# A change to a kernel

A Trainium2 kernel in raw Bass. Each change is traced through the code before it is run; then its result is given, and at the end why.

## The kernel

This version passes the check below. Parts that the changes do not touch are left out, as marked.

~~~python
import struct
from contextlib import ExitStack
import concourse.bass as bass
from concourse import mybir
class Steps:
    def __init__(self, eng, sem):
        self.eng, self.sem, self.count = eng, sem, 0
    def done(self, instruction):
        self.add(instruction)
        self.wait()
    def add(self, instruction):
        instruction.then_inc(self.sem, 1)
# ... lines 13 to 21 left out
    left, parts = struct.unpack("f", struct.pack("f", value))[0], []
# ... lines 23 to 31 left out
def lm_tower_kernel(nc, x, pos_table, nest_table, seg_table, tok_w, w_qkv, w_out, b_out, proj,
# ... lines 33 to 41 left out
    B, S = x.shape
    P = 128
    D = tok_w.shape[1]
    SEQS = B
    TILES = B * S // P
    HEADS, DH = 8, 64
    HC = HEADS // 2
    HD = HEADS * DH
    NNEST, NSEG = nest_table.shape[0], seg_table.shape[0]
    E = w_gate.shape[1]
# ... lines 52 to 54 left out
    TOP = 2
    LN_EPS, D_EPS, TOP_EPS = 1e-5, 1e-4, 0.01
    SLOT = 32
    PARTS = 3
    D_EPS_PARTS = bf16_parts(D_EPS, PARTS)
    TR = SLOT * PARTS
# ... lines 61 to 66 left out
    DX = D + E
    WEIGHT_AT, SECOND_AT, PLACE_AT = D + E, D + E + 1, D + E + 2
# ... lines 69 to 75 stand in the diff
    RING = 6
    GROUPS = -(-FTILES // RING)
    DIGITS = RING + 2
    assert DIGITS * E_BITS <= 24
    EARLY_SEQS = L1 - 2
# ... lines 81 to 85 left out
    SUMMED = 2 * EARLY_SEQS
# ... lines 87 to 91 left out
    def live(n, count=SEQS):
        return not isinstance(n, int) or 0 <= n < count
# ... lines 94 to 109 left out
        def __init__(self, eng, body, groups=None, known=None):
# ... lines 111 to 124 left out
    def slot_tiles(eng, body, groups=None, loops=SUMMED_BY // RING - EARLY // RING):
# ... lines 126 to 137 left out
    with ctx:
        def sb(name, shape, dt=f32):
            return ctx.enter_context(nc.sbuf_tensor(name, shape, dt))
        def pb(name, shape):
            return ctx.enter_context(nc.psum_tensor(name, shape, f32))
        def sem(name):
            return ctx.enter_context(nc.semaphore(name))
        ident = sb("ident", [P, P])
        before = sb("before", [P, P], bf16)
        ones = sb("ones", [P, P], bf16)
        part_ones = sb("part_ones", [TR, P], bf16)
        eps_parts = sb("eps_parts", [TR, HC], bf16)
        token_at = sb("token_at", [P, TILES - SUMMED, P])
# ... lines 151 to 154 left out
        centre = sb("centre", [P, P])
        minus_one = sb("minus_one", [P, 2])
        top_eps = sb("top_eps", [P, 2])
        one = sb("one", [P, 2])
# ... lines 159 to 163 left out
        token_id = sb("token_id", [P, TILES])
        tile_id = sb("tile_id", [P, FTILES])
        pad_rows = sb("pad_rows", [P, E, ROW])
        empty_rows = sb("empty_rows", [P, EMPTIES, ROW])
        tok_rows = sb("tok_rows", [P, 3, D])
        pos_rows = sb("pos_rows", [P, 2, D])
        nest_rows = sb("nest_rows", [TR, D])
        seg_rows = sb("seg_rows", [TR, D])
        bias_rows = sb("bias_rows", [TR, D])
        proj_diag = sb("proj_diag", [P, P])
        qkv_rows = sb("qkv_rows", [P, 3 * HC, D])
        out_rows = sb("out_rows", [P, HD])
        gate_w = sb("gate_w", [P, E])
        gate_b = sb("gate_b", [P, E])
        gate_c = sb("gate_c", [P, E])
        bias_col = sb("bias_col", [P, 1])
        bias_cols = sb("bias_cols", [P, P])
# ... lines 181 to 184 left out
        rows_T = sb("rows_T", [P, 2 * P + 2 * TR])
        proj_T = sb("proj_T", [P, P])
        out_w = sb("out_w", [P, HC, DX])
        pos_bias = sb("pos_bias", [P, 2, DX])
        table = sb("table", [TR, DX], bf16)
        bias_table = sb("bias_table", [TR, D], bf16)
# ... lines 191 to 206 stand in the diff
        segments = sb("segments", [B, S], bf16)
        row_of = sb("row_of", [TR, 2 * (HALF * S + P)], bf16)
        one_hot = sb("one_hot", [TR, HOTS, P + S], bf16)
        change = sb("change", [TR, 2, S], bf16)
# ... lines 211 to 226 left out
        rows = sb("rows", [P, 3, 2, ROW])
# ... lines 228 to 278 left out
        y_sum = sb("y_sum", [P, TOP, SUMMED, D])
# ... lines 280 to 285 left out
        joined_to = sb("joined_to", [P, JOINED])
# ... lines 287 to 292 stand in the diff
        ps_qT = pb("ps_qT", [P, HD])
        ps_out = pb("ps_out", [P, 2, HD])
        ps_oy = pb("ps_oy", [P, HD])
        ps_ln = pb("ps_ln", [P, HD])
        ps_ctx = ps_qT[:, 0:HC * (DH + 1)].rearrange("p (c d) -> p c d", c=HC)
# ... lines 298 to 304 left out
        ids_dram = nc.dram_tensor("ids_dram", [2, 2, B, P], bf16)
# ... lines 306 to 308 left out
        s_tok_w = sem("token_weights_in")
        s_tok_c = sem("token_weights_centred")
        s_emb_w = sem("embedding_weights_in")
        s_att_w = sem("attention_weights_in")
        s_bias_w = sem("out_bias_in")
        s_gate_w = sem("gate_weights_in")
        s_gate_p, s_gate_c = sem("gate_weights_centred"), sem("centred_gate_weights_ready")
        s_bias_cols = sem("out_bias_spread")
        s_ffn_w = sem("ffn_weights_in")
        s_zero = sem("rows_zeroed")
        s_ident = sem("ident_made")
        s_const = sem("constants_made")
# ... lines 321 to 323 left out
        s_ids_out = sem("ids_in_dram")
        s_row_head, s_row = sem("first_rows_in"), sem("rows_in")
# ... lines 326 to 332 stand in the diff
        s_tab, s_tab_hi = sem("qkv_tables_done"), sem("qkv_table_highs")
        s_tab_out = sem("qkv_tables_split")
        s_idle = sem("idle_operand_made")
        s_tab_one, s_tab_mid, s_tab_two = sem("qkv_table_rests"), sem("qkv_table_mids"), sem("qkv_table_last_rests")
        s_out_T, s_out_w = sem("out_weights_transposed"), sem("out_weights_ready")
# ... lines 338 to 385 left out
        s_tot = sem("last_totals_ready")
# ... lines 387 to 393 stand in the diff
            eng.dma_start(slots_dram[bass.ds(at, P), :], pad_rows[:, e, :]).then_inc(s_pad, 16)
# ... lines 395 to 397 left out
        y_at = [y_dram[k * B * S:(k + 1) * B * S, :].rearrange("(p t) d -> p t d", p=P) for k in range(TOP)]
        out_at = out.rearrange("b (j p) d -> j p b d", j=2, p=P)
        def write(eng, first, last, src):
            eng.dma_start(out_at[first // B, :, first % B:first % B + last - first, :], src).then_inc(s_out, 16)
        def read_sum(eng, n):
# ... lines 403 to 408 left out
            for k in range(TOP):
                eng.dma_start(y_sum[:, k, at, :], y_at[k][:, at, :]).then_inc(s_read[c], 16)
# ... lines 411 to 413 left out
        def zero_last(eng):
            for k in range(TOP):
                eng.dma_start(y_at[k][:, SUMMED:TILES, :], y_last[:, 0, :, :]).then_inc(s_y_zero, 16)
        def read_last(eng, k):
            landed(eng, PLACED)
            eng.wait_ge(s_sum, Y_LAST)
            for c in range(Y_LAST):
                at = slice(c * Y_TILES, c * Y_TILES + Y_TILES)
                eng.dma_start(y_last[:, k, at, :], y_at[k][:, SUMMED + c * Y_TILES:SUMMED + c * Y_TILES + Y_TILES, :])\
                    .then_inc(s_back[c], 16)
        def write_last(eng, c):
            eng.wait_ge(s_tot, c + 1)
            first = SUMMED + c * Y_TILES
# ... lines 427 to 446 stand in the diff
            sp.wait_ge(s_ids, 2)
            sp.dma_start(ids_dram[0, :, :, :].rearrange("j b s -> b j s"),
                         nesting[:, :].rearrange("b (j s) -> b j s", j=2)).then_inc(s_ids_out, 16)
            sp.wait_ge(s_ids_out, 32)
# ... lines 451 to 460 stand in the diff
                .then_inc(s_ffn_w, 16)
            sp.dma_start(w2_all[:, :, FC * D:], b_two.rearrange("(o e) d -> o e d", o=1).to_broadcast([P, E, D]))\
# ... lines 463 to 508 left out
        def _(pool):
            step = Steps(pool, s_pool)
            nc.gpsimd.memset(nest_rows[:, :], 0.0)
            nc.gpsimd.memset(seg_rows[:, :], 0.0)
            nc.gpsimd.memset(bias_rows[:, :], 0.0)
            nc.gpsimd.memset(proj_diag[:, :], 0.0).then_inc(s_zero, 1)
            step.done(nc.gpsimd.memset(ident[:, :], 0.0))
            nc.gpsimd.affine_select(out=ident[:, :], in_=ident[:, :], compare_op=ALU.not_equal, fill=1.0, base=0,
                                    pattern=[[-1, P]], channel_multiplier=1).then_inc(s_ident, 1)
# ... lines 518 to 527 left out
            nc.gpsimd.affine_select(out=centre[:, :], in_=centre[:, :], compare_op=ALU.not_equal, fill=1.0 - 1.0 / D,
                                    base=0, pattern=[[-1, P]], channel_multiplier=1).then_inc(s_ident, 1)
            for j in range(2):
                at = j * (HALF * S + P)
                nc.gpsimd.memset(row_of[:, at:at + P], -1.0).then_inc(s_row_gap, 1)
            for r in range(PARTS):
                step.done(nc.gpsimd.iota(table_id[SLOT * r:SLOT * r + SLOT, :], [[0, 1]], base=0, channel_multiplier=1,
                                         allow_small_or_imprecise_dtypes=True))
# ... lines 536 to 550 left out
            nc.gpsimd.iota(expert_id[:, :], [[1, E]], base=0, channel_multiplier=0,
                           allow_small_or_imprecise_dtypes=True)
            nc.gpsimd.iota(expert_at[:, :], [[CAP, E + 1]], base=0, channel_multiplier=0,
                           allow_small_or_imprecise_dtypes=True)
            nc.gpsimd.iota(next_row[:, :], [[CAP, E]], base=0, channel_multiplier=0,
# ... lines 556 to 568 stand in the diff
                nc.gpsimd.iota(pad_rows[:, :, PLACE_AT:ROW], [[P, E], [0, E]], base=CHOICES, channel_multiplier=1,
                               allow_small_or_imprecise_dtypes=True)
                nc.gpsimd.iota(empty_rows[:, :, PLACE_AT:ROW], [[P, EMPTIES], [0, E]], base=CHOICES + E * P,
                               channel_multiplier=1, allow_small_or_imprecise_dtypes=True).then_inc(s_pads, 1)
# ... lines 573 to 614 left out
            def scatter(p, a, first=0, last=2 * TOP, changed=None):
# ... lines 616 to 623 left out
                for j, k in [(n // TOP, n % TOP) for n in range(first, last)]:
                    nc.gpsimd.indirect_dma_start(
                        slots_dram[:, :], bass.IndirectOffsetOnAxis(row_id[:, place_of(p, a), j, k:k + 1], 0),
                        rows[:, place_of(p, a), j, :], None)\
                        .then_inc(s_late[a] if p >= EARLY_SEQS else s_slots[a], 16)
            def sequence(p, a, half):
                if live(p - 3):
                    weigh(p - 3, 1 - a)
# ... lines 632 to 643 stand in the diff
                    return
# ... lines 645 to 670 left out
        @block.scalar
# ... lines 672 to 684 stand in the diff
            def table_low(n):
                act.wait_ge(s_tab_two, n + 1)
                nc.scalar.activation(qkv_table[0:SLOT, n, :], rest_two[:, n, :], ACT.Copy).then_inc(s_tab_out, 1)
# ... lines 688 to 719 stand in the diff
                    .then_inc(s_kp, 1)
            def v_copy(t, p, b, a):
# ... lines 722 to 724 left out
                nc.scalar.activation(v_ones[:, a, :, 0:DH], ps_v[:, :].rearrange("p (h d) -> p h d", h=HEADS),
                                     ACT.Copy, scale=rstd[:, b, a:a + 1]).then_inc(s_vo, 1)
            def qT_exp(t, a):
                act.wait_ge(s_qT, t + 1)
                wait(act, s_o, t - 1)
                nc.scalar.activation(qT[:, a, :, :], ps_qT[:, :], ACT.Exp).then_inc(s_qTr, 1)
            def context_copy(t, a):
                act.wait_ge(s_c, t + 1)
                nc.scalar.activation(context[0:DH, a, :, 0, :], ps_ctx[0:DH], ACT.Copy)
                nc.scalar.activation(context[DH:P, a, :, 1, :], ps_ctx[DH:P], ACT.Copy).then_inc(s_cr, 1)
            def oT_copy(t, a):
                act.wait_ge(s_oT, t + 1)
                nc.scalar.activation(oT[:, a, :, :], ps_oy[:, :], ACT.Copy).then_inc(s_oTr, 1)
            def y_copy(t):
                act.wait_ge(s_y, t + 1)
                nc.scalar.activation(h[:, t, :], ps_oy[:, 0:DX], ACT.Copy).then_inc(s_h2, 1)
# ... lines 741 to 759 left out
            def slot_tile(n, a, i, experts):
                if live(n + 1, FTILES):
                    act.wait_ge(s_sT, n + 2)
                    nc.scalar.activation(sT[:, (a + 1) % 2, :], ps_slot[:, 0:P], ACT.Copy).then_inc(s_sTr, 1)
# ... lines 764 to 778 left out
            def sequence(p, a, half):
                for j in range(2):
                    t = 2 * p + j
                    if live(p):
                        context_copy(t, j)
# ... lines 784 to 790 stand in the diff
                        early.until(0)
# ... lines 792 to 802 stand in the diff
                    if live(t - 1, TILES):
                        y_copy(t - 1)
                    if t == TILES - 2:
                        act.wait_ge(s_b1, 1)
                        nc.scalar.activation(b1_T[:, :], ps_b1, ACT.Copy).then_inc(s_b1r, 1)
# ... lines 808 to 833 left out
        def _(dve):
            step = Steps(dve, s_vec)
            nc.vector.memset(idle[:, :], 0.0).then_inc(s_idle, 1)
            step.done(nc.vector.memset(zeros[:, :], 0.0))
            dve.wait_ge(s_tok, 16)
            step.done(nc.vector.tensor_scalar(other[:, :], tokens[:, :], 39990, None, ALU.is_gt))
# ... lines 840 to 864 stand in the diff
                    .then_inc(s_tab_one, 1)
            def last_rest_of_qkv(n):
# ... lines 867 to 886 stand in the diff
                nc.vector.tensor_scalar(one_hot[:, p % HOTS, :], row_of[:, at:at + P + S], table_id[:, 0:1], None,
                                        ALU.is_equal).then_inc(s_hot, 1)
            def embedding_stats(t):
                dve.wait_ge(s_emb, t + 1)
                nc.vector.bn_stats(stats[:, t % 2, :], ps_ln[:, 0:D]).then_inc(s_st, 1)
# ... lines 892 to 896 left out
            def moments_of(a, st, first, out_sem):
                for j in range(2):
                    last = nc.vector.bn_aggr(moments[:, a, first + j, :], st[:, j, :])
                last.then_inc(out_sem, 1)
# ... lines 901 to 1140 left out
            def spread_out(n, expert):
# ... lines 1142 to 1146 left out
                nc.vector.tensor_scalar(spread[i], token_at[:, :, :], to, None, ALU.is_equal).then_inc(s_spread, 1)
# ... lines 1148 to 1155 left out
            def even(p, a):
                t = 2 * p
                more, q_more, choice = live(t + 1, TILES), live(t + 2, TILES), live(p - 3)
                if more:
                    k_found = head_max(t + 1, ps_k, 1, s_k)
                    step.until(k_found)
# ... lines 1162 to 1167 stand in the diff
                    step.until(q_found)
                    q_found = scale_q_max(t + 2, 0)
# ... lines 1170 to 1181 left out
                    listed = tiles_up(listed)
                if choice:
# ... lines 1184 to 1190 stand in the diff
                    listed = tiles_counted(listed)
                if live(p):
# ... lines 1193 to 1254 left out
                    divide(t, 1)
# ... lines 1256 to 1263 stand in the diff
                    dve.wait_ge(s_groups, 1)
                    early.load()
                    dve.wait_ge(s_ffn_w, 16 * FFN_DMAS)
# ... lines 1267 to 1273 stand in the diff
            early.until(2)
# ... lines 1275 to 1350 left out
        def _(pe):
            pe.wait_ge(s_idle, 1)
            for _ in range(IDLE):
                nc.tensor.matmul(ps_oy[:, :], idle[:, 0:P], idle[:, :], start=True, stop=True)
            pe.wait_ge(s_ident, 1)
            pe.wait_ge(s_emb_w, 16 * EMB_DMAS)
            idn = ident[:, :]
            for a in range(2):
# ... lines 1359 to 1427 stand in the diff
                                 stop=(t % B == B - 1), skip_group_check=True).then_inc(s_emb, 1)
            def product(n, ps, t, a, j, out_sem):
                if t == B:
                    position_product(n, 1, ps[:, :], False)
                last = t % B == B - 1
                nc.tensor.matmul(ps[:, :], change[:, a, j * P:j * P + P], qkv_table[:, n, :], start=False, stop=last, skip_group_check=True)\
                    .then_inc(out_sem, 1)
            def q_product(t, p, a, j):
                pe.wait_ge(s_change, p + 1)
                wait(pe, s_qs, t)
                if t == 0:
                    pe.wait_ge(s_tab_out, 1)
                product(0, ps_q, t, a, j, s_q)
            def k_product(t, a, j):
                wait(pe, s_ks, t)
                if t == 0:
                    pe.wait_ge(s_tab_out, 2)
                product(1, ps_k, t, a, j, s_k)
            def v_product(t, a, j):
                wait(pe, s_vo, t)
                if t == 0:
                    pe.wait_ge(s_tab_out, 3)
                product(2, ps_v, t, a, j, s_v)
            def q_transpose(t, a):
                pe.wait_ge(s_qs, t + 1)
                if t == 0:
                    pe.wait_ge(s_out_w, 2)
                wait(pe, s_cr, t)
                if t % 2 == 1:
                    wait(pe, s_rankr, t // 2 - 2)
                for c in range(HC):
                    last = nc.tensor.transpose(ps_qT[:, c * P:c * P + P], q_prime[:, a, c * P:c * P + P], idn)
                last.then_inc(s_qT, 1)
            def context_product(t, a):
# ... lines 1462 to 1467 left out
                                            v_ones[:, a, n, :], start=True, stop=True)
# ... lines 1469 to 1474 stand in the diff
                pe.wait_ge(s_cr, t + 1)
                for c in range(HC):
                    at = c % 2 * 2 * (DH + 1)
                    last = nc.tensor.matmul(ps_out[:, c // 2, at:at + 2 * (DH + 1)], qT[:, a, c, :],
# ... lines 1479 to 1495 left out
            def rank_product(p):
                pe.wait_ge(s_mask, p + 1)
                pe.wait_ge(s_cr, min(2 * (p + 3) + 1, TILES))
# ... lines 1499 to 1503 left out
                nc.tensor.matmul(ranks[:, 2 * E:3 * E], ones[:, :], mask[:, 1, :], start=False, stop=True)\
                    .then_inc(s_rank, 1)
            def sequence(p, a, half):
                for j in range(2):
# ... lines 1508 to 1515 stand in the diff
                        v_product(t + 2, 1 - a, j)
                    if j == 0 and live(p - 3):
# ... lines 1518 to 1531 stand in the diff
                        b1_transpose()
                    if t == TILES - 1:
                        early.until(0)
                    if live(t - 1, TILES):
                        y_product(t - 1, 1 - j)
            def b1_transpose():
                pe.wait_ge(s_b1_w, 16)
                pe.wait_ge(s_qs, TILES)
                nc.tensor.transpose(ps_b1, b1_rows[:, :], ident[0:E * FC, 0:E * FC]).then_inc(s_b1, 1)
            def slot_tile(n, a, i, experts):
                if live(n + 1, FTILES):
                    b = (a + 1) % RING
                    if isinstance(n, int) and n == -1:
                        pe.wait_ge(s_st, TILES)
                    pe.wait_ge(s_slot[b], 16 * (i + 1 if b == a + 1 else i + 2))
                    wait(pe, s_sTr, n + 1)
                    nc.tensor.transpose(ps_slot[:, 0:P], slot_rows[:, b, 0:D], idn).then_inc(s_sT, 1)
# ... lines 1549 to 1617 left out
~~~

## The check

Each version is built for the chip and then run in the instruction-level simulator with its race detector on. The run must end, and the outputs must be finite and agree with the reference within bounds. A version can fail by a data race, a semaphore race, a deadlock, NaN or inf, wrong values, a read of memory that it has not written, or a refusal by the build. The simulator fills memory that was never written with NaN and refuses most reads of bytes that still belong to an earlier tile. The race detector takes semaphore waits and drains, with what follows from them, as order. Queue order serves between TensorE's matmuls and transposes, except in the row-tile case below; on another engine it does not order a compute instruction's write after an earlier compute instruction's read, whatever the distance. It also counts as data races, when nothing orders them, two engines on one PSUM bank and 32-partition quadrant, reads included; two matmuls from different row tiles of one tiling mode into one bank and quadrant; and two Pool instructions in which different Q7 cores both read or both write the same 16 partitions, the cores being counted from each operand's start partition. A wait on an engine's compute instruction covers its earlier compute instructions. Most reads of SBUF or PSUM bytes last written under another tensor's name are refused, padding included.

## Change 1, to the kernel above

~~~diff
--- before.py
+++ after.py
@@ -69,7 +69,7 @@
     ROW = PLACE_AT + E
     HOTS = 4
     PLACES = CHOICES + E * P + EMPTIES * P
-    IDLE = 20
+    IDLE = 10
     HALF = SEQS // 2
     L1 = SEQS - 2
     HEAD_SEQS = 2
@@ -191,16 +191,16 @@
         tok_sum = sb("tok_sum", [P, 3])
         tok_mean = sb("tok_mean", [P, 3])
         tok_c = sb("tok_c", [P, 3, D])
+        table_sum = sb("table_sum", [TR, DX])
         zT = sb("zT", [P, TR + 2 * P])
         w_in = sb("w_in", [P, 3, HD])
         qkv_table = sb("qkv_table", [TR, 3, HD], bf16)
         idle = sb("idle", [P, HD], bf16)
         tokens = sb("tokens", [B, S], i32)
         zeros = sb("zeros", [B, S])
-        fall = sb("fall", [B, S])
+        rise = sb("rise", [B, S])
         other = sb("other", [B, S])
         depth = sb("depth", [B, S])
-        ceiling = sb("ceiling", [B, S])
         nesting = sb("nesting", [B, S], bf16)
         seg_count = sb("seg_count", [B, S], i32)
         seg_int = sb("seg_int", [B, S], i32)
@@ -287,6 +287,8 @@
         rest = y_sum[0:2 * SLOT, :, :, :].rearrange("p k t d -> p (k t d)")[:, 0:6 * HD]
         rest_one = rest[0:2 * SLOT, 0:3 * HD].rearrange("p (n c) -> p n c", n=3)
         rest_two = rest[0:SLOT, 3 * HD:6 * HD].rearrange("p (n c) -> p n c", n=3)
+        small = y_sum[0:TR, :, :, :].rearrange("p k t d -> p (k t d)")[:, 6 * HD:6 * HD + 3 * DX]
+        small_one, small_two, nothing = [small[:, n * DX:n * DX + DX] for n in range(3)]
         ps_q = pb("ps_q", [P, HD])
         ps_k = pb("ps_k", [P, HD])
         ps_v = pb("ps_v", [P, HD])
@@ -326,7 +328,10 @@
         s_t1 = sem("setup_transposed")
         s_t1c = sem("setup_copied")
         s_wT = sem("weight_products")
-        s_wTc = sem("tables_split")
+        s_table_sum, s_table_in = sem("table_sum_done"), sem("table_sum_copied")
+        s_table, s_bias_parts = sem("table_split"), sem("out_bias_split")
+        s_pos, s_pos_in = sem("position_rows_done"), sem("position_rows_ready")
+        s_out_rows = sem("out_weights_in")
         s_zT = sem("centred_tables_done")
         s_zTc = sem("centred_tables_copied")
         s_w_in = sem("input_weights_ready")
@@ -387,7 +392,7 @@
         s_turn = sem("turns_to_place")
         s_out = sem("out_written")
         block = ctx.enter_context(nc.Block())
-        EMB_DMAS, ATT_DMAS, FFN_DMAS, GATE_DMAS = 7, 4, E + 2, 3
+        EMB_DMAS, ATT_DMAS, FFN_DMAS, GATE_DMAS = 3, 3, E + 2, 3
         def pad(eng, e):
             eng.wait_ge(s_pad_at, 1)
             at = eng.value_load(pad_at[0:1, e:e + 1], min_val=0, max_val=EMPTY - P)
@@ -427,20 +432,24 @@
             write(eng, first, first + Y_TILES, y_last[:, 0, c * Y_TILES:c * Y_TILES + Y_TILES, :])
         def place_of(p, a):
             return 2 if p == SEQS - 1 else a
-        def load_tables(eng, r):
-            eng.dma_start(nest_rows[SLOT * r:SLOT * r + NNEST, :], nest_table[:, :]).then_inc(s_emb_w, 16)
-            eng.dma_start(seg_rows[SLOT * r + NNEST:SLOT * r + NNEST + NSEG, :], seg_table[:, :]).then_inc(s_emb_w, 16)
+        def all_parts(rows, first, count):
+            return rows[:, :].rearrange("(r o) d -> r o d", r=PARTS)[:, first:first + count, :]
+        def to_all_parts(table, count):
+            return table.rearrange("(r n) d -> r n d", r=1).to_broadcast([PARTS, count, D])
         @block.sync
         def _(sp):
             sp.dma_start(tokens[:, :], x[:, :]).then_inc(s_tok, 16)
             sp.dma_start(tok_rows[:, :, :], tok_w.rearrange("(a p) h -> p a h", p=P)).then_inc(s_tok_w, 16)
             sp.dma_start(pos_rows[:, :, :], pos_table[0:S, :].rearrange("(a p) h -> p a h", p=P)).then_inc(s_emb_w, 16)
             sp.wait_ge(s_zero, 1)
-            load_tables(sp, 0)
-            load_tables(sp, 1)
-            for r in range(PARTS):
-                sp.dma_start(bias_rows[SLOT * r:SLOT * r + 1, :], b_out.rearrange("(o d) -> o d", o=1))\
-                    .then_inc(s_bias_w, 16)
+            sp.dma_start(all_parts(nest_rows, 0, NNEST), to_all_parts(nest_table[:, :], NNEST)).then_inc(s_emb_w, 16)
+            sp.dma_start(all_parts(seg_rows, NNEST, NSEG), to_all_parts(seg_table[:, :], NSEG)).then_inc(s_emb_w, 16)
+            sp.dma_start(all_parts(bias_rows, 0, 1), to_all_parts(b_out.rearrange("(o d) -> o d", o=1), 1))\
+                .then_inc(s_bias_w, 16)
+            sp.dma_start(gate_w[:, :], w_gate[:, :]).then_inc(s_gate_w, 16)
+            sp.dma_start(gate_b[:, :], b_gate.rearrange("(o d) -> o d", o=1).to_broadcast([P, E])).then_inc(s_gate_w, 16)
+            sp.dma_start(bias_col[:, :], b_out.rearrange("(d o) -> d o", o=1)).then_inc(s_gate_w, 16)
+            sp.dma_start(out_rows[:, :], w_out[:, :]).then_inc(s_out_rows, 16)
             sp.wait_ge(s_ids, 1)
             sp.dma_start(ids_dram[1, :, :, :].rearrange("j b s -> b j s"),
                          segments[:, :].rearrange("b (j s) -> b j s", j=2)).then_inc(s_ids_out, 16)
@@ -451,10 +460,9 @@
             for j, first, last, done in ((0, 0, 2 * HEAD_SEQS, s_row_head), (0, 2 * HEAD_SEQS, B, s_row),
                                          (1, 0, B, s_row)):
                 at = j * (HALF * S + P) + P + first * P
-                for r in range(PARTS):
-                    sp.dma_start(row_of[SLOT * r:SLOT * r + SLOT, at:at + (last - first) * P],
-                                 ids_dram[:, j, first:last, :].rearrange("(k o) b s -> k o (b s)", o=1)
-                                 .to_broadcast([2, SLOT // 2, (last - first) * P])).then_inc(done, 16)
+                sp.dma_start(row_of[:, at:at + (last - first) * P].rearrange("(r k o) n -> r k o n", r=PARTS, k=2),
+                             ids_dram[:, j, first:last, :].rearrange("(r k o) b s -> r k o (b s)", r=1, o=1)
+                             .to_broadcast([PARTS, 2, SLOT // 2, (last - first) * P])).then_inc(done, 16)
             sp.dma_start(b1_rows[:, :], b_one.rearrange("e (c p) -> (e c) p", p=P))\
                 .then_inc(s_b1_w, 16)
             sp.dma_start(w1_all[:, :].rearrange("p (e f) -> p e f", e=E), w_one.rearrange("e d f -> d e f"))\
@@ -556,13 +564,18 @@
                            allow_small_or_imprecise_dtypes=True)
             nc.gpsimd.iota(token_id[:, :], [[1, TILES]], base=0, channel_multiplier=TILES,
                            allow_small_or_imprecise_dtypes=True)
-            nc.gpsimd.iota(token_at[:, :, :], [[1, TILES - SUMMED], [TILES, P]], base=SUMMED, channel_multiplier=0,
-                           allow_small_or_imprecise_dtypes=True)
             nc.gpsimd.iota(tile_id[:, :], [[1, FTILES]], base=0, channel_multiplier=0,
                            allow_small_or_imprecise_dtypes=True).then_inc(s_const, 1)
+            def split(parts, whole, width, out_sem):
+                one, two = small_one[:, 0:width], small_two[:, 0:width]
+                step.done(nc.gpsimd.tensor_tensor(parts, whole, nothing[:, 0:width], ALU.add))
+                step.done(nc.gpsimd.tensor_tensor(one[0:2 * SLOT], whole[0:2 * SLOT], parts[0:2 * SLOT], ALU.subtract))
+                step.done(nc.gpsimd.tensor_tensor(parts[0:2 * SLOT], one[0:2 * SLOT], nothing[0:2 * SLOT, 0:width], ALU.add))
+                step.done(nc.gpsimd.tensor_tensor(two[0:SLOT], one[0:SLOT], parts[0:SLOT], ALU.subtract))
+                nc.gpsimd.tensor_tensor(parts[0:SLOT], two[0:SLOT], nothing[0:SLOT, 0:width], ALU.add).then_inc(out_sem, 1)
             def make_padding():
-                pool.wait_ge(s_wTc, 3)
                 pool.wait_ge(s_tab_out, 3)
+                pool.wait_ge(s_bias_parts, 1)
                 step.add(nc.gpsimd.memset(y_last[:, 0, :, :], 0.0))
                 step.add(nc.gpsimd.memset(pad_rows[:, :, :], 0.0))
                 step.done(nc.gpsimd.memset(empty_rows[:, :, :], 0.0))
@@ -632,12 +645,24 @@
                     scatter(p - 3, 1 - a, last=3, changed=p + 2 if live(p + 2) else None)
                 elif live(p + 2):
                     change_of(p + 2, a)
+                if p == -2:
+                    nc.gpsimd.iota(token_at[:, :, :], [[1, TILES - SUMMED], [TILES, P]], base=SUMMED,
+                                   channel_multiplier=0, allow_small_or_imprecise_dtypes=True)
                 if p == 1:
                     make_padding()
                 scale(p, a)
                 if live(p - 3):
                     scatter(p - 3, 1 - a, first=3)
+            step.done(nc.gpsimd.memset(nothing, 0.0))
+            pool.wait_ge(s_table_in, 1)
+            split(table[:, :], table_sum[:, :], DX, s_table)
+            pool.wait_ge(s_bias_w, 16)
+            pool.wait_ge(s_table, 1)
+            split(bias_table[:, :], bias_rows[:, :], D, s_bias_parts)
             pool.wait_ge(s_gate_w, 16 * GATE_DMAS)
+            pool.wait_ge(s_const, 1)
+            nc.gpsimd.tensor_tensor(bias_cols[:, :], ones[:, :], bias_col[:, :].to_broadcast([P, P]), ALU.mult)\
+                .then_inc(s_bias_cols, 1)
             sequences(sequence)
             def place_y(n, a, i, experts):
                 if not live(n, PLACED):
@@ -672,13 +697,8 @@
         def _(act):
             act.dma_start(qkv_rows[:, :, :], w_qkv.rearrange("(a p) c -> p a c", p=P)).then_inc(s_att_w, 16)
             act.wait_ge(s_zero, 1)
-            load_tables(act, 2)
             for r in range(2):
                 act.dma_start(proj_diag[DH * r:DH * r + DH, DH * r:DH * r + DH], proj[:, :]).then_inc(s_att_w, 16)
-            act.dma_start(out_rows[:, :], w_out[:, :]).then_inc(s_att_w, 16)
-            act.dma_start(gate_w[:, :], w_gate[:, :]).then_inc(s_gate_w, 16)
-            act.dma_start(gate_b[:, :], b_gate.rearrange("(o d) -> o d", o=1).to_broadcast([P, E])).then_inc(s_gate_w, 16)
-            act.dma_start(bias_col[:, :], b_out.rearrange("(d o) -> d o", o=1)).then_inc(s_gate_w, 16)
             def table_mid(n):
                 act.wait_ge(s_tab_one, n + 1)
                 nc.scalar.activation(qkv_table[0:2 * SLOT, n, :], rest_one[:, n, :], ACT.Copy).then_inc(s_tab_mid, 1)
@@ -688,32 +708,39 @@
             act.wait_ge(s_t1, 1)
             nc.scalar.activation(rows_T[:, :], ps_q[:, 0:2 * P + 2 * TR], ACT.Copy).then_inc(s_t1c, 1)
             act.wait_ge(s_t1, 2)
-            nc.scalar.activation(proj_T[:, :], ps_k[:, 0:P], ACT.Copy).then_inc(s_t1c, 1)
+            nc.scalar.activation(proj_T[:, :], ps_oy[:, 0:P], ACT.Copy).then_inc(s_t1c, 1)
             act.wait_ge(s_zT, 1)
             nc.scalar.activation(zT[:, :], ps_ln[:, 0:TR + 2 * P], ACT.Copy).then_inc(s_zTc, 1)
-            act.wait_ge(s_gate_p, 1)
-            nc.scalar.activation(gate_c[:, :], ps_k[:, 0:E], ACT.Copy).then_inc(s_gate_c, 1)
             act.wait_ge(s_wT, 1)
             nc.scalar.activation(w_in[:, 0, :], ps_out[:, 0, :], ACT.Copy, scale=DH ** -0.5).then_inc(s_w_in, 1)
+            act.wait_ge(s_table_sum, 1)
+            nc.scalar.activation(table_sum[:, :], ps_k[0:TR, 0:DX], ACT.Copy).then_inc(s_table_in, 1)
             act.wait_ge(s_wT, 2)
             nc.scalar.activation(w_in[:, 1, :], ps_out[:, 1, :], ACT.Copy).then_inc(s_w_in, 1)
+            act.wait_ge(s_gate_p, 1)
+            nc.scalar.activation(gate_c[:, :], ps_qT[:, 0:E], ACT.Copy).then_inc(s_gate_c, 1)
             act.wait_ge(s_tab, 1)
             nc.scalar.activation(qkv_table[:, 0, :], ps_oy[0:TR, :], ACT.Copy).then_inc(s_tab_hi, 1)
-            act.wait_ge(s_wT, 3)
-            nc.scalar.activation(w_in[:, 2, :], ps_v[:, :], ACT.Copy).then_inc(s_w_in, 1)
             act.wait_ge(s_tab, 2)
             nc.scalar.activation(qkv_table[:, 1, :], ps_qT[0:TR, :], ACT.Copy).then_inc(s_tab_hi, 1)
             table_mid(0)
             table_mid(1)
+            act.wait_ge(s_wT, 3)
+            nc.scalar.activation(w_in[:, 2, :], ps_v[:, :], ACT.Copy).then_inc(s_w_in, 1)
             table_low(0)
             table_low(1)
             act.wait_ge(s_tab, 3)
             nc.scalar.activation(qkv_table[:, 2, :], ps_out[0:TR, 0, :], ACT.Copy).then_inc(s_tab_hi, 1)
             table_mid(2)
-            act.wait_ge(s_out_T, 1)
-            nc.scalar.activation(out_w[:, :, 0:D], ps_qT[:, :], ACT.Copy).then_inc(s_out_w, 1)
-            nc.scalar.activation(out_w[:, :, D:DX], ps_oy[:, 0:HC * E].rearrange("p (c e) -> p c e", c=HC), ACT.Copy)\
-                .then_inc(s_out_w, 1)
+            def attention_constants():
+                act.wait_ge(s_out_T, 1)
+                nc.scalar.activation(out_w[:, :, 0:D], ps_qT[:, :], ACT.Copy).then_inc(s_out_w, 1)
+                nc.scalar.activation(out_w[:, :, D:DX], ps_oy[:, 0:HC * E].rearrange("p (c e) -> p c e", c=HC), ACT.Copy)\
+                    .then_inc(s_out_w, 1)
+                table_low(2)
+                act.wait_ge(s_pos, 1)
+                nc.scalar.activation(pos_bias[:, :, :], ps_out[:, 1, 0:2 * DX].rearrange("p (a d) -> p a d", a=2), ACT.Copy)\
+                    .then_inc(s_pos_in, 1)
             def k_exp(t, b, a):
                 act.wait_ge(s_ks, t + 1)
                 nc.scalar.activation(k_prime[:, a, :], k_prime[:, a, :], ACT.Exp, scale=rstd[:, b, a:a + 1])\
@@ -784,7 +811,7 @@
                     if j == 0 and live(p - 3):
                         exps_of(p - 3, 1 - a)
                     if p == -1 and j == 0:
-                        table_low(2)
+                        attention_constants()
                     if live(t - 1, TILES):
                         oT_copy(t - 1, 1 - j)
                     if t == TILES - 1:
@@ -792,11 +819,13 @@
                     if j == 1 and live(p - 2):
                         wait(act, s_slots[a], 16 * 2 * TOP * (half - 1))
                         normalize_second(p - 2, a)
+                    if t == -1:
+                        qT_exp(0, 0)
                     if live(t + 1, TILES):
                         k_exp(t + 1, (p + j) % 2, 1 - j)
                     if j == 0 and live(p - 3):
                         row_places(p - 3, 1 - a)
-                    if live(t + 1, TILES):
+                    if live(t, TILES) and live(t + 1, TILES):
                         qT_exp(t + 1, 1 - j)
                     if live(t + 2, TILES):
                         v_copy(t + 2, p + 1, 1 - a, j)
@@ -840,25 +869,17 @@
             step.done(nc.vector.tensor_tensor_scan(seg_count[:, :], other[:, :], zeros[:, :], 0.0, ALU.add, ALU.add))
             step.done(nc.vector.tensor_scalar(seg_int[:, :], seg_count[:, :], NSEG - 1, None, ALU.bitwise_and))
             nc.vector.tensor_scalar(segments[:, :], seg_int[:, :], float(NNEST), None, ALU.add).then_inc(s_ids, 1)
-            step.done(nc.vector.tensor_scalar(fall[:, :], tokens[:, :], 40, None, ALU.is_equal))
-            for code, op in ((123, ALU.add), (91, ALU.add), (41, ALU.subtract), (125, ALU.add), (93, ALU.add)):
-                step.done(nc.vector.scalar_tensor_tensor(fall[:, :], tokens[:, :], code, fall[:, :], ALU.is_equal, op))
             dve.wait_ge(s_tok_w, 16)
             step.done(nc.vector.tensor_reduce(tok_sum[:, :], tok_rows[:, :, :], AX.X, ALU.add))
             step.done(nc.vector.tensor_scalar(tok_mean[:, :], tok_sum[:, :], 1.0 / D, None, ALU.mult))
             nc.vector.tensor_tensor(tok_c[:, :, :], tok_rows[:, :, :], tok_mean[:, :, None].to_broadcast([P, 3, D]),
                                     ALU.subtract).then_inc(s_tok_c, 1)
-            step.done(nc.vector.tensor_tensor_scan(depth[:, :], fall[:, :], zeros[:, :], 0.0, ALU.add, ALU.add))
-            step.done(nc.vector.tensor_tensor_scan(ceiling[:, :], depth[:, :], zeros[:, :], 0.0, ALU.max, ALU.max))
-            step.done(nc.vector.tensor_tensor(depth[:, :], ceiling[:, :], depth[:, :], ALU.subtract))
+            step.done(nc.vector.tensor_scalar(rise[:, :], tokens[:, :], 41, None, ALU.is_equal))
+            for code, op in ((125, ALU.add), (93, ALU.add), (40, ALU.subtract), (123, ALU.add), (91, ALU.add)):
+                step.done(nc.vector.scalar_tensor_tensor(rise[:, :], tokens[:, :], code, rise[:, :], ALU.is_equal, op))
+            step.done(nc.vector.tensor_tensor_scan(depth[:, :], rise[:, :], zeros[:, :], 0.0, ALU.add, ALU.max))
             nc.vector.tensor_scalar(nesting[:, :], depth[:, :], float(NNEST - 1), 0.0, ALU.min, ALU.max)\
                 .then_inc(s_ids, 1)
-            def split_table(parts, whole, one, two):
-                step.done(nc.vector.tensor_copy(parts, whole))
-                step.done(nc.vector.tensor_tensor(one, whole[0:2 * SLOT], parts[0:2 * SLOT], ALU.subtract))
-                step.done(nc.vector.tensor_copy(parts[0:2 * SLOT], one))
-                step.done(nc.vector.tensor_tensor(two, one[0:SLOT], parts[0:SLOT], ALU.subtract))
-                return nc.vector.tensor_copy(parts[0:SLOT], two)
             def rest_of_qkv(n, whole):
                 dve.wait_ge(s_tab_hi, n + 1)
                 nc.vector.tensor_tensor(rest_one[:, n, :], whole[0:2 * SLOT], qkv_table[0:2 * SLOT, n, :], ALU.subtract)\
@@ -867,20 +888,10 @@
                 dve.wait_ge(s_tab_mid, n + 1)
                 nc.vector.tensor_tensor(rest_two[:, n, :], rest_one[0:SLOT, n, :], qkv_table[0:SLOT, n, :], ALU.subtract)\
                     .then_inc(s_tab_two, 1)
-            dve.wait_ge(s_bias_w, 16 * PARTS)
-            split_table(bias_table[:, :], bias_rows[:, :], rest_one[:, 0, 0:D], rest_two[:, 0, 0:D]).then_inc(s_wTc, 1)
-            dve.wait_ge(s_gate_w, 16 * GATE_DMAS)
-            dve.wait_ge(s_const, 1)
-            nc.vector.tensor_scalar(bias_cols[:, :], ones[:, :], bias_col[:, :], None, ALU.mult).then_inc(s_bias_cols, 1)
             rest_of_qkv(0, ps_oy[0:TR, :])
             rest_of_qkv(1, ps_qT[0:TR, :])
             last_rest_of_qkv(0)
             last_rest_of_qkv(1)
-            dve.wait_ge(s_wT, 4)
-            split_table(table[:, :], ps_ln[0:TR, 0:DX], rest_one[:, 2, 0:DX], rest_two[:, 2, 0:DX]).then_inc(s_wTc, 1)
-            nc.vector.tensor_copy(pos_bias[:, :, :], ps_ln[:, DX:3 * DX].rearrange("p (a d) -> p a d", a=2))\
-                .then_inc(s_wTc, 1)
-            rest_of_qkv(2, ps_out[0:TR, 0, :])
             def hot(p):
                 wait(dve, s_y, 2 * (p - HOTS) + 2)
                 at = p * S if p < HALF else p * S + P
@@ -1162,6 +1173,8 @@
                     subtract_k_max(t + 1, 1)
                 if q_more:
                     q_found = head_max(t + 2, ps_q, 0, s_q)
+                if p == -1:
+                    last_rest_of_qkv(2)
                 if choice:
                     ranked = read_ranks(p - 3)
                 if q_more:
@@ -1184,7 +1197,7 @@
                     step.until(located)
                     give_rows(p - 3, 1 - a)
                 if p + 2 == HEAD_SEQS:
-                    dve.wait_ge(s_row, 2 * 16 * PARTS)
+                    dve.wait_ge(s_row, 2 * 16)
                 if live(p + 2):
                     hot(p + 2)
                 if p == L1:
@@ -1256,8 +1269,8 @@
             early = EarlyTiles(dve, slot_tile, group_experts, s_groups)
             def sequence(p, a, half):
                 even(p, a)
-                if p == -1:
-                    last_rest_of_qkv(2)
+                if p == -2:
+                    rest_of_qkv(2, ps_out[0:TR, 0, :])
                 if p == L1 + 1:
                     early_words(0, FIRST + 2)
                     words_of(0, FIRST // RING)
@@ -1267,7 +1280,8 @@
                     early.until(0)
                 odd(p, a)
             dve.wait_ge(s_row_gap, 2)
-            dve.wait_ge(s_row_head, 16 * PARTS)
+            dve.wait_ge(s_row_head, 16)
+            dve.wait_ge(s_const, 1)
             sequences(sequence)
             dve.wait_ge(s_b1r, 1)
             late, lates = FIRST, EARLY - FIRST
@@ -1359,69 +1373,79 @@
                 nc.tensor.transpose(ps_q[:, a * P:a * P + P], pos_rows[:, a, :], idn)
             nc.tensor.transpose(ps_q[:, 2 * P:2 * P + TR], nest_rows[:, :], ident[0:TR, 0:TR])
             nc.tensor.transpose(ps_q[:, 2 * P + TR:2 * P + 2 * TR], seg_rows[:, :], ident[0:TR, 0:TR]).then_inc(s_t1, 1)
+            nest_T, seg_T = rows_T[:, 2 * P:2 * P + TR], rows_T[:, 2 * P + TR:2 * P + 2 * TR]
+            pe.wait_ge(s_tok_w, 16)
+            pe.wait_ge(s_t1c, 1)
+            nc.tensor.matmul(ps_k[0:TR, 0:D], nest_T, tok_rows[:, 1, :], start=True, stop=False)
+            nc.tensor.matmul(ps_k[0:TR, 0:D], seg_T, tok_rows[:, 2, :], start=False, stop=True)
             pe.wait_ge(s_att_w, 16 * ATT_DMAS)
-            nc.tensor.transpose(ps_k[:, 0:P], proj_diag[:, :], idn).then_inc(s_t1, 1)
+            nc.tensor.transpose(ps_oy[:, 0:P], proj_diag[:, :], idn).then_inc(s_t1, 1)
             pe.wait_ge(s_tok_c, 1)
-            pe.wait_ge(s_t1c, 1)
-            nest_T, seg_T = rows_T[:, 2 * P:2 * P + TR], rows_T[:, 2 * P + TR:2 * P + 2 * TR]
             nc.tensor.matmul(ps_ln[:, 0:TR], tok_c[:, 1, :], nest_T, start=True, stop=False)
             nc.tensor.matmul(ps_ln[:, 0:TR], tok_c[:, 2, :], seg_T, start=False, stop=True)
             nc.tensor.matmul(ps_ln[:, TR:TR + 2 * P], tok_c[:, 0, :], rows_T[:, 0:2 * P], start=True, stop=True)\
                 .then_inc(s_zT, 1)
             pe.wait_ge(s_t1c, 2)
-            pe.wait_ge(s_gate_w, 16 * GATE_DMAS)
-            pe.wait_ge(s_ident, 2)
-            nc.tensor.matmul(ps_k[:, 0:E], centre[:, :], gate_w[:, :], start=True, stop=True).then_inc(s_gate_p, 1)
             for n in range(2):
                 for c in range(HC):
                     last = nc.tensor.matmul(ps_out[:, n, c * P:c * P + P], qkv_rows[:, n * HC + c, :], proj_T[:, :],
                                             start=True, stop=True)
                 last.then_inc(s_wT, 1)
+                if n == 0:
+                    pe.wait_ge(s_zTc, 1)
+                    pe.wait_ge(s_gate_w, 16 * GATE_DMAS)
+                    nc.tensor.matmul(ps_k[0:TR, D:DX], zT[:, 0:TR], gate_w[:, :], start=True, stop=True)\
+                        .then_inc(s_table_sum, 1)
+            pe.wait_ge(s_ident, 2)
+            nc.tensor.matmul(ps_qT[:, 0:E], centre[:, :], gate_w[:, :], start=True, stop=True).then_inc(s_gate_p, 1)
             def table_product(n, ps):
                 pe.wait_ge(s_w_in, n + 1)
                 nc.tensor.matmul(ps, zT[:, 0:TR], w_in[:, n, :], start=True, stop=True).then_inc(s_tab, 1)
             def position_product(n, j, ps, stop):
                 return nc.tensor.matmul(ps, zT[:, TR + j * P:TR + j * P + P], w_in[:, n, :], start=True, stop=stop,
                                         skip_group_check=not stop)
-            pe.wait_ge(s_zTc, 1)
             table_product(0, ps_oy[0:TR, :])
+            pe.wait_ge(s_gate_c, 1)
+            table_product(1, ps_qT[0:TR, :])
+            position_product(0, 0, ps_q[:, :], False)
             for c in range(HC):
                 last = nc.tensor.transpose(ps_v[:, c * P:c * P + P], qkv_rows[:, 2 * HC + c, :], idn)
             last.then_inc(s_wT, 1)
-            table_product(1, ps_qT[0:TR, :])
-            position_product(0, 0, ps_q[:, :], False)
-            pe.wait_ge(s_gate_c, 1)
+            pe.wait_ge(s_table_in, 1)
             position_product(1, 0, ps_k[:, :], False)
             table_product(2, ps_out[0:TR, 0, :])
-            nc.tensor.matmul(ps_ln[0:TR, 0:D], nest_T, tok_rows[:, 1, :], start=True, stop=False)
-            nc.tensor.matmul(ps_ln[0:TR, 0:D], seg_T, tok_rows[:, 2, :], start=False, stop=True)
-            nc.tensor.matmul(ps_ln[0:TR, D:DX], zT[:, 0:TR], gate_w[:, :], start=True, stop=True)
-            pe.wait_ge(s_bias_cols, 1)
-            pe.wait_ge(s_wTc, 1)
-            for a in range(2):
-                at = DX + a * DX
-                nc.tensor.matmul(ps_ln[:, at:at + D], rows_T[:, a * P:a * P + P], tok_rows[:, 0, :], start=True, stop=False)
-                nc.tensor.matmul(ps_ln[:, at:at + D], part_ones[:, :], bias_table[:, :], start=False, stop=True)
-                nc.tensor.matmul(ps_ln[:, at + D:at + DX], zT[:, TR + a * P:TR + a * P + P], gate_w[:, :],
-                                 start=True, stop=False)
-                last = nc.tensor.matmul(ps_ln[:, at + D:at + DX], bias_cols[:, :], gate_c[:, :], start=False, stop=True)
-            last.then_inc(s_wT, 1)
-            position_product(2, 0, ps_v[:, :], False)
-            pe.wait_ge(s_tab_out, 2)
+            pe.wait_ge(s_out_rows, 16)
+            pe.wait_ge(s_tab_one, 2)
             for c in range(HC):
                 nc.tensor.transpose(ps_qT[:, c * P:c * P + P], out_rows[:, c * P:c * P + P], idn)
             for c in range(HC):
                 last = nc.tensor.matmul(ps_oy[:, c * E:c * E + E], out_rows[:, c * P:c * P + P], gate_c[:, :],
                                         start=True, stop=True)
             last.then_inc(s_out_T, 1)
-            pe.wait_ge(s_wTc, 3)
             pe.wait_ge(s_const, 1)
+            def position_rows():
+                pe.wait_ge(s_bias_cols, 1)
+                pe.wait_ge(s_bias_parts, 1)
+                for a in range(2):
+                    at = a * DX
+                    nc.tensor.matmul(ps_out[:, 1, at:at + D], rows_T[:, a * P:a * P + P], tok_rows[:, 0, :],
+                                     start=True, stop=False)
+                    nc.tensor.matmul(ps_out[:, 1, at:at + D], part_ones[:, :], bias_table[:, :], start=False, stop=True)
+                    nc.tensor.matmul(ps_out[:, 1, at + D:at + DX], zT[:, TR + a * P:TR + a * P + P], gate_w[:, :],
+                                     start=True, stop=False)
+                    last = nc.tensor.matmul(ps_out[:, 1, at + D:at + DX], bias_cols[:, :], gate_c[:, :],
+                                            start=False, stop=True)
+                last.then_inc(s_pos, 1)
+                pe.wait_ge(s_w_in, 3)
+                position_product(2, 0, ps_v[:, :], False)
             def embed_positions(half):
                 nc.tensor.matmul(ps_ln[:, 0:D], rows_T[:, half * P:half * P + P], tok_rows[:, 0, :], start=True, stop=False,
                                  skip_group_check=True)
             def embed(t, p, a, j):
                 pe.wait_ge(s_change, p + 1)
                 wait(pe, s_st, t)
+                if t == 0:
+                    pe.wait_ge(s_table, 1)
                 if t % B == 0:
                     embed_positions(t // B)
                 nc.tensor.matmul(ps_ln[:, 0:D], change[:, a, j * P:j * P + P], table[:, 0:D], start=False,
@@ -1469,6 +1493,8 @@
                 last.then_inc(s_c, 1)
             def out_product(t, a):
                 wait(pe, s_or, t)
+                if t == 0:
+                    pe.wait_ge(s_pos_in, 1)
                 for r in range(2):
                     nc.tensor.matmul(heads[:, r, :, DH], part_ones[:, :], eps_parts[:, :], start=True, stop=False,
                                      skip_group_check=True)
@@ -1508,8 +1534,10 @@
                     t = 2 * p + j
                     if live(p):
                         context_product(t, j)
-                    if live(t + 2, TILES):
+                    if live(t + 2, TILES) and t > -2:
                         q_product(t + 2, p + 1, 1 - a, j)
+                    if t == -1:
+                        q_transpose(0, 0)
                     if live(t - 1, TILES):
                         o_transpose(t - 1, 1 - j)
                     if live(t + 2, TILES) and p >= 0:
@@ -1518,14 +1546,19 @@
                         rank_product(p - 3)
                     if j == 1 and live(p + 2):
                         embed(2 * p + 4, p + 2, a, 0)
+                    if t == -3:
+                        q_product(0, 0, a, 0)
+                        k_product(0, a, 0)
                     if live(p):
                         out_product(t, j)
-                    if live(t + 2, TILES):
+                    if live(t + 2, TILES) and t > -2:
                         k_product(t + 2, 1 - a, j)
                     if j == 1 and live(p + 2):
                         embed(2 * p + 5, p + 2, a, 1)
-                    if live(t + 1, TILES):
+                    if live(t, TILES) and live(t + 1, TILES):
                         q_transpose(t + 1, 1 - j)
+                    if t == -2:
+                        position_rows()
                     if p == -1:
                         v_product(t + 2, 1 - a, j)
                     if t == TILES - 2:
~~~

### Trace

1. Hunks in order.
- `IDLE` 20 to 10: fewer idle matmuls on `ps_oy`.
- `table_sum` added, `ceiling` dropped, `fall` becomes `rise`.
- `small_one`, `small_two`, `nothing` become views of `y_sum` after column 6*HD.
- Semaphores: `s_wTc` goes; seven come (`s_table_sum`, `s_table_in`, `s_table`, `s_bias_parts`, `s_pos`, `s_pos_in`, `s_out_rows`).
- `EMB_DMAS` 7 to 3, `ATT_DMAS` 4 to 3; loads merged over PARTS; gate and out weights move to the SP queue.
- `row_of` loads: one DMA each instead of three.
- Pool: `split`, `bias_cols`, late `token_at`, new waits in `make_padding`.
- ACT: `proj_T` from `ps_oy`, `table_sum` from `ps_k`, `gate_c` from `ps_qT`, `attention_constants`, an earlier `qT_exp(0, 0)`.
- DVE: one-scan depth, table splits removed, `rest_of_qkv(2)` at p = -2, `last_rest_of_qkv(2)` inside `even(-1)`.
- PE: new setup order, `position_rows`, q and k of tile 0 at t = -3, `q_transpose(0, 0)` at t = -1.

2. DMA counts. `s_emb_w`: pos, nest, seg = 3, waited at 48. `s_att_w`: qkv and two proj blocks = 48. `s_gate_w`: gate_w, gate_b, bias_col = 48. `s_bias_w`: one DMA, Pool waits 16. `s_row_head`: one, DVE waits 16. `s_row`: two, DVE waits `2 * 16`. All agree.

3. Merged destinations. `all_parts` gives `nest_rows` dims of three blocks stepping 32 rows, then NNEST stepping one row, then D. Does the second dim reach other partitions? The Trainium skill's DMA page warns that an SBUF-side pattern whose non-leading dim steps whole partitions builds, runs and mis-addresses on the chip. The bias load is free of this, its second dim having size 1. The nest and seg loads have that form; `row_of` has it as `r k o n`, though its three partition dims are evenly spaced. By flat indexing every row goes where the three old DMAs put it: 32r + o. The check runs the simulator, and no printed line settles whether it copies the chip's reading. This stays open as the main risk.

4. Depth. Old: `fall` ends as closes minus opens (the subtract with code 41 negates the opens), and depth is max(0, running maximum) minus the running sum. New: `rise` is opens minus closes (the subtract with 40 negates the closes), and the scan makes state = max(rise + state, 0). These are the same reflected walk: "( ) ) (" gives 1, 0, 0, 1 either way. The final clamp is unchanged.

5. Pool `split`. `step.done(nc.gpsimd.memset(nothing, 0.0))` writes the zeros first. `table_sum` is in SBUF, written by ACT before `s_table_in`, so Pool touches no PSUM. Each dependent stage has `step.done`; the last signals `s_table`, and `pool.wait_ge(s_table, 1)` precedes reuse of the scratch. All operands start at partition 0, so a core keeps its own 16 partitions. For `bias_rows`, SP waited `s_zero` before its DMA, so the memset is ordered too. The scratch needs 6*HD + 3*DX = 3072 + 3*(128 + E) columns of `y_sum`; B is not printed, so the bound cannot be formed, and it needs only about seven early sequences.

6. `bias_cols` waits `s_gate_w` 48 and `s_const`, which covers `bias_col` and the constants. DVE lost its `s_gate_w` wait; PE waits 48 before `s_table_sum`, ACT passes that before `s_tab_hi`, and DVE waits `s_tab_hi`. Order is retained for `gate_b`, which Pool reads after its own `s_gate_w` wait.

7. `token_at` is now written after `s_const`. Can `spread_out` read it too early? Pool runs `change_of(1)` at p = -1, after this iota; PE's `embed(2)` needs `s_change` 2, and DVE's stats of tile 2 need `s_emb` 3. `spread_out` serves late tiles, after this chain.

8. PE setup banks.
- `ps_k` takes the nest and seg sums, a closed group, then columns D:DX with another start, which clears bits and not data. ACT copies after `s_table_sum`; `position_product(1, 0, ps_k...)` waits `s_table_in`.
- `ps_oy`: the proj transpose, copied by ACT under `s_t1c` 2, waited before `table_product(0)`.
- `ps_qT`: the gate product, copied under `s_gate_c`, waited before `table_product(1)`.
- Out transposes overwrite `ps_qT`, and the matmuls with `gate_c` overwrite `ps_oy`, after `s_tab_one` 2, by which DVE's reads are done; ACT's `s_tab_hi` copies came before those reads.
- `ps_out` bank 0: `s_w_in` 3 covers the `w_in` 0 copy. Bank 1: `position_rows` follows `s_w_in` 2. No unordered pair is found.

9. Deadlock around the third table. PE issues `table_product(2)` before the sequences; it needs `s_w_in` 3, which ACT gives after `table_mid(1)`, which needs only DVE's first two rests. ACT's `table_mid(2)` waits `s_tab_one` 3, from DVE at p = -2 after `even(-2)`. `hot(0)` needs row DMAs whose ids DVE made earlier. PE at t = -3 runs `embed(0)` (`s_change` 1, `s_table` 1), then q and k of tile 0 (`s_tab_out` 1 and 2, signalled before ACT's wait on the third). No cycle appears.

10. At p = -1: DVE's `head_max(0)` needs `s_q` 1, given at t = -3; then `last_rest_of_qkv(2)` needs `s_tab_mid` 3. ACT's `table_low(2)` follows, then `s_pos`. PE at t = -2 runs `position_rows` before `v_product(0)`, so ACT's `s_pos` is issued without needing `s_tab_out` 3. At t = -1 `q_product(1)` waits `s_qs` 1, and `q_transpose(0, 0)` waits `s_out_w` 2, given before ACT waits for `s_pos`. The two engines do not wait for each other.

11. Indices of the moved products. Old: p = -1 with `1 - a`; new: p = -2 with `a`. As `a` alternates, this is the same `change` half. The guard `t > -2` skips only the tile already done. `qT_exp(0, 0)` runs at t = -1, tile 1 at t = 0; none is lost or doubled.

12. `position_rows` writes columns 0 to 2*DX of bank 1, within 512. `out_product(0)` waits `s_pos_in`, so ACT's copy is over. DVE's read of bank 0 precedes `s_tab_out` 3, waited by `v_product(0)` earlier on PE. The new `pos_bias` writer is also covered by `s_pos_in` before any attention output exists.

13. Weighing. Counts, banks, order and arithmetic close on printed lines. The riskiest new access is the partition-stepping DMA of step 3: on the chip's reading it would misplace rows; by flat indexing, `[:, first:first + count, :]` names the very rows the old DMAs wrote. With nothing else open, a pass is the likelier forecast, with real doubt.

Verdict before the run: it passes the check (chance of passing: 62 in 100).

### Result

The version was refused by the build.

~~~text
AssertionError: Cannot rearrange SBTensorHandle or PSumTensorHandle across different partitions
  line 1648, in kernel: lm_tower_kernel(nc, *args)
  line 439, in lm_tower_kernel: @block.sync
  line 445, in _: sp.dma_start(all_parts(nest_rows, 0, NNEST), to_all_parts(nest_table[:, :], NNEST)).then_inc(s_emb_w, 16)
  line 436, in all_parts: return rows[:, :].rearrange("(r o) d -> r o d", r=PARTS)[:, first:first + count, :]
~~~

## Trying a fix

The build refuses `rearrange` on an SBUF tensor across partitions, at line 436 in `all_parts`, called for `nest_rows` on line 445. The pattern `(r o) d -> r o d` splits the 96 partitions of `nest_rows` into 3 blocks of 32. Step 3 doubted this access, but took it to build. `seg_rows` and `bias_rows` use the same helper, and `row_of` splits its partitions by `(r k o) n`, so these would be refused too. A repair has to name each block by a plain partition slice, which takes one DMA per block. The counts must follow: 1 + 2 * 3 = 7 for `s_emb_w`, 3 for `s_bias_w` and `s_row_head`, 6 for `s_row`. All else in the change can stand.

~~~diff
--- before.py
+++ after.py
@@ -393,5 +393,5 @@
         s_out = sem("out_written")
         block = ctx.enter_context(nc.Block())
-        EMB_DMAS, ATT_DMAS, FFN_DMAS, GATE_DMAS = 3, 3, E + 2, 3
+        EMB_DMAS, ATT_DMAS, FFN_DMAS, GATE_DMAS = 1 + 2 * PARTS, 3, E + 2, 3
         def pad(eng, e):
             eng.wait_ge(s_pad_at, 1)
@@ -433,8 +433,8 @@
         def place_of(p, a):
             return 2 if p == SEQS - 1 else a
-        def all_parts(rows, first, count):
-            return rows[:, :].rearrange("(r o) d -> r o d", r=PARTS)[:, first:first + count, :]
-        def to_all_parts(table, count):
-            return table.rearrange("(r n) d -> r n d", r=1).to_broadcast([PARTS, count, D])
+        def to_all_parts(eng, rows, first, count, src, done):
+            for r in range(PARTS):
+                at = SLOT * r + first
+                eng.dma_start(rows[at:at + count, :], src).then_inc(done, 16)
         @block.sync
         def _(sp):
@@ -443,8 +443,7 @@
             sp.dma_start(pos_rows[:, :, :], pos_table[0:S, :].rearrange("(a p) h -> p a h", p=P)).then_inc(s_emb_w, 16)
             sp.wait_ge(s_zero, 1)
-            sp.dma_start(all_parts(nest_rows, 0, NNEST), to_all_parts(nest_table[:, :], NNEST)).then_inc(s_emb_w, 16)
-            sp.dma_start(all_parts(seg_rows, NNEST, NSEG), to_all_parts(seg_table[:, :], NSEG)).then_inc(s_emb_w, 16)
-            sp.dma_start(all_parts(bias_rows, 0, 1), to_all_parts(b_out.rearrange("(o d) -> o d", o=1), 1))\
-                .then_inc(s_bias_w, 16)
+            to_all_parts(sp, nest_rows, 0, NNEST, nest_table[:, :], s_emb_w)
+            to_all_parts(sp, seg_rows, NNEST, NSEG, seg_table[:, :], s_emb_w)
+            to_all_parts(sp, bias_rows, 0, 1, b_out.rearrange("(o d) -> o d", o=1), s_bias_w)
             sp.dma_start(gate_w[:, :], w_gate[:, :]).then_inc(s_gate_w, 16)
             sp.dma_start(gate_b[:, :], b_gate.rearrange("(o d) -> o d", o=1).to_broadcast([P, E])).then_inc(s_gate_w, 16)
@@ -461,7 +460,8 @@
                                          (1, 0, B, s_row)):
                 at = j * (HALF * S + P) + P + first * P
-                sp.dma_start(row_of[:, at:at + (last - first) * P].rearrange("(r k o) n -> r k o n", r=PARTS, k=2),
-                             ids_dram[:, j, first:last, :].rearrange("(r k o) b s -> r k o (b s)", r=1, o=1)
-                             .to_broadcast([PARTS, 2, SLOT // 2, (last - first) * P])).then_inc(done, 16)
+                for r in range(PARTS):
+                    sp.dma_start(row_of[SLOT * r:SLOT * r + SLOT, at:at + (last - first) * P],
+                                 ids_dram[:, j, first:last, :].rearrange("(k o) b s -> k o (b s)", o=1)
+                                 .to_broadcast([2, SLOT // 2, (last - first) * P])).then_inc(done, 16)
             sp.dma_start(b1_rows[:, :], b_one.rearrange("e (c p) -> (e c) p", p=P))\
                 .then_inc(s_b1_w, 16)
@@ -657,5 +657,5 @@
             pool.wait_ge(s_table_in, 1)
             split(table[:, :], table_sum[:, :], DX, s_table)
-            pool.wait_ge(s_bias_w, 16)
+            pool.wait_ge(s_bias_w, 16 * PARTS)
             pool.wait_ge(s_table, 1)
             split(bias_table[:, :], bias_rows[:, :], D, s_bias_parts)
@@ -1198,5 +1198,5 @@
                     give_rows(p - 3, 1 - a)
                 if p + 2 == HEAD_SEQS:
-                    dve.wait_ge(s_row, 2 * 16)
+                    dve.wait_ge(s_row, 2 * 16 * PARTS)
                 if live(p + 2):
                     hot(p + 2)
@@ -1281,5 +1281,5 @@
                 odd(p, a)
             dve.wait_ge(s_row_gap, 2)
-            dve.wait_ge(s_row_head, 16)
+            dve.wait_ge(s_row_head, 16 * PARTS)
             dve.wait_ge(s_const, 1)
             sequences(sequence)
~~~

Each destination is now a plain partition slice, the form that the passing kernel used, and no printed SBUF rearrange splits partitions. The waits become 112, 48, 48 and 96, matching the DMAs issued on each semaphore. The refusal came early in the build, so a fault in the Pool splits, the new setup order or the scratch in `y_sum` could still show. Traced through, these hold, which makes a pass likelier than not. Chance of passing: 77 in 100.

The patched version passed the check.

The run confirms that the partition split was the fault: the patched version passes, though it was not run on a chip. The patch cures the fault and gives up only the merging of the loads; all stay on SP. "A repair has to name each block by a plain partition slice" is too strong: a DRAM source already holding the three copies could feed one whole-partition DMA (not run). The `row_of` hunk was not tested alone. "Traced through, these hold" went too far for the scratch in `y_sum`: its bound needs the value of `B`, which is not printed; the passing run speaks for it.

## Why change 1 failed

The rule is the builder's own: a `rearrange` of an SBUF or PSUM handle may regroup free dims but not split its partition dim. Before the change the loads that it merges cut partitions only by slices such as `SLOT * r`, and reshaped only the DRAM side. The Trainium skill's DMA page says that a non-leading dim stepping whole partitions "Builds and runs"; a split made through this builder's `rearrange` does not get that far.

On a chip. The build refuses this version, so no program exists and nothing reaches a chip.

The trace in hindsight. Step 3 reached the right lines but asked the wrong question of them. It asked where the rows land, leaning on the DMA page's warning about a pattern that builds, and not whether `rearrange` accepts the split. Step 13 kept that and forecast a pass. Step 3 freed the bias load only of that warning; the refusal falls on the `rearrange` before the slice, and all three loads share it. Step 13's "With nothing else open" is also false, because step 5 had left the bound of the scratch in `y_sum` unformed; the patched version keeps that scratch and passes.

The printed code held a hint: `rest` uses `"p k t d -> p (k t d)"` and `ps_ctx` uses `"p (c d) -> p c d"`, leaving the partition dim whole. The DMA counts of step 2 are right for the failing version.

To carry over. When a `rearrange` is put on an SBUF or PSUM tensor, as here to merge per-slice DMAs into one, check whether the pattern splits the partition dim; this builder refuses that, so replicate by partition slices or on the DRAM side, and recount the semaphore waits.
